# Attention scores in one three-bank PSUM tensor, with one Exp per key tile over both query halves and the semaphore counts rescaled to match

A Trainium2 kernel in raw Bass, reviewed for correctness before it was run.

## The reference

~~~python
import numpy as np
import jax
import jax.numpy as jnp
def _softmax(x, axis=-1):
    return jax.nn.softmax(x, axis=axis)
def _gelu(x):
    return jax.nn.gelu(x, approximate=True)
def _silu(x):
    return jax.nn.silu(x)
def _sigmoid(x):
    return jax.nn.sigmoid(x)
def _layernorm(x, axis=-1, eps=1e-05):
    m = jnp.mean(x, axis=axis, keepdims=True)
    v = jnp.var(x, axis=axis, keepdims=True)
    return (x - m) / jnp.sqrt(v + eps)
def _scatter_add(tgt, idx, src, axis=0):
    return tgt.at[idx].add(src)
def _segment_sum(src, seg, n):
    return jax.ops.segment_sum(src, seg, n)
kernel_name = 'mk_cond_resid_d1_seqx_r2_324d77'
def setup_inputs(seed: int=0):
    np.random.seed(seed)
    _w = jnp.asarray
    def _rec_inputs():
        import jax
        import jax.numpy as jnp
        _rk = jax.random.key(seed)
        x = 7.22e-05 + 1 * jax.random.normal(jax.random.fold_in(_rk, 1), (16, 512, 1024), jnp.float32)
        _lenS = 512 - jax.random.randint(jax.random.fold_in(_rk, 7), (16,), 0, max(1, 512 // 4) + 1, jnp.int32)
        _lenS2 = 512 - jax.random.randint(jax.random.fold_in(_rk, 8), (16,), 0, max(1, 512 // 4) + 1, jnp.int32)
        cond_2048 = jax.random.bernoulli(jax.random.fold_in(_rk, 11), 0.5063, (16, 1024)).astype(jnp.float32)
        return (x, cond_2048)
    x, cond_2048 = _rec_inputs()
    def _L0_cond_setup():
        import jax, jax.numpy as jnp
        import numpy as np
        NH = 8
        NEG = -1e+30
        key = jax.random.key(seed)
        k1, k2, k3, k4 = jax.random.split(key, 4)
        B, D, T = (4, 512, 1024)
        x = jax.random.normal(k1, (B, D, T), dtype=jnp.float32)
        mask = jax.random.randint(k2, (B, T), 0, 2).astype(jnp.float32)
        lim = float(np.sqrt(6.0 / (D + D)))
        Wq = jax.random.uniform(k3, (D, D), dtype=jnp.float32, minval=-lim, maxval=lim)
        Wo = jax.random.uniform(k4, (D, D), dtype=jnp.float32, minval=-lim, maxval=lim)
        return {'x': x, 'mask': mask, 'Wq': Wq, 'Wo': Wo}
    _L0_cond_all = _L0_cond_setup()
    _L0_cond_in = {k: v for k, v in _L0_cond_all.items() if k in ('Wq', 'Wo')}
    del _L0_cond_all
    return {'x': x, 'cond_2048': cond_2048, 'L0_cond_Wq': _L0_cond_in['Wq'], 'L0_cond_Wo': _L0_cond_in['Wo']}
def reference(x, cond_2048, L0_cond_Wq, L0_cond_Wo):
    import jax
    import jax.numpy as jnp
    def _L0_cond_ref(x, mask, Wq, Wo):
        import jax, jax.numpy as jnp
        import numpy as np
        NH = 8
        NEG = -1e+30
        B, D, T = x.shape
        dk = D // NH
        scale = 1.0 / jnp.sqrt(jnp.asarray(dk, x.dtype))
        xt = jnp.transpose(x, (0, 2, 1))
        q = xt @ Wq.T
        qh = q.reshape(B, T, NH, dk).transpose(0, 2, 1, 3)
        scores = scale * jnp.einsum('bhqd,bhkd->bhqk', qh, qh)
        cmask = mask[:, None, None, :]
        rmask = mask[:, None, :, None]
        logits = (scores * cmask + (1.0 - cmask) * NEG) * rmask
        attn = jax.nn.softmax(logits, axis=-1)
        ctx = jnp.einsum('bhqk,bhkd->bhqd', attn, qh)
        ctx = ctx.transpose(0, 2, 1, 3).reshape(B, T, D)
        out = ctx @ Wo.T
        return jnp.transpose(out, (0, 2, 1))
    x = x + _L0_cond_ref(x, cond_2048, L0_cond_Wq, L0_cond_Wo)
    return x
_drawn_inputs = setup_inputs
def setup_inputs(seed=0):
    import zlib
    import numpy as np
    out = dict(_drawn_inputs(seed))
    spreads = {}
    factors = {}
    for name, (base, spread) in spreads.items():
        noise = np.random.default_rng([zlib.crc32(name.encode()), seed]).standard_normal(out[name].shape)
        drawn = base * np.exp(spread * noise) if base else spread * noise
        out[name] = jnp.asarray(drawn.astype(out[name].dtype))
    for name, factor in factors.items():
        out[name] = (out[name] * factor).astype(out[name].dtype)
    return out
~~~

## The kernel before

This version passed the check below.

Parts that the change does not touch are left out, as marked.

~~~python
from contextlib import ExitStack
import concourse.bass as bass
from concourse import mybir
P = 128
F32 = mybir.dt.float32
F32R = mybir.dt.float32r
BF16 = mybir.dt.bfloat16
F16 = mybir.dt.float16
I32 = mybir.dt.int32
ALU = mybir.AluOpType
ACT = mybir.ActivationFunctionType
AX = mybir.AxisListType
HEADS = 8
DK = 64
PAIRS = HEADS // 2
NEG = -1e30
SLOTS = 4
OPA, OPB, OPY, OPX = range(4)
PROJ_AT = [(0, 3), (1, 3), (2, 3), (4, 2), (4, 3), (5, 3), (6, 3), (7, 3)]
V_AT = (0, 1)
XT_AT = [(3, 1), (3, 2), (3, 3), (3, 4), (4, 0)]
OUT_AT = [(1, 2), (1, 4), (2, 0), (2, 2), (2, 3)]
XBAR_AT, W_AT = (7, 1), (7, 3)
MT_AT = 1
RECIPROCAL_AT = [(2, 1), (2, 1), (2, 1), (2, 1)]
SCALE_AT = [(3, 0), (3, 1)]
CTX_HIGH_AT = 4
CTX_LOW_AT = (1, 0)
MASKS_AT, MASKED_AT = (2, 4, 1), (3, 0)
SUM_AT = [(4, 0, 1), (4, 1, 0), (4, 1, 1), (5, 1, 0), (5, 1, 1), (5, 2, 1), (6, 1, 0), (6, 1, 1), (6, 2, 0)]
ADD_W_FROM, SCATTER_TAIL_FROM, GATHER_TAIL_FROM = 0, 5, 17
class Form:
    def __init__(self, name, NT, R, T, NP, NA, split):
        self.name, self.NT, self.R, self.T = name, NT, R, T
        self.C = NT * R
# ... lines 36 to 45 left out
def misc_jobs(form, has_prev, has_next):
    NT = form.NT
# ... lines 48 to 71 left out
TWO_PARTS = ("proj", "out", "w")
LATE = ("proj", "out", "w", "xT")
# ... lines 74 to 76 left out
def pool_jobs(form, has_prev, has_next):
    NT, NTAIL = form.NT, form.NTAIL
# ... lines 79 to 118 left out
def with_banks(form):
# ... lines 120 to 130 left out
    def one_later(two_back):
        return [(name, arg, back - 1) for name, arg, back in two_back]
    def count(table):
        return sum(map(len, table.values()))
    tables = [misc_jobs(form, False, True), misc_jobs(form, True, True), misc_jobs(form, True, False)]
    assert count(tables[1]) % 2 == 0
    front, end = give(front_jobs(form), 0, [None, None])
    at = len(front)
    first, end = give_table(tables[0], at, end)
    at += count(tables[0])
    mid, same_end = give_table(tables[1], at, one_later(end))
    assert same_end == end
    last, end = give_table(tables[2], at, one_later(end))
    tail, _ = give(tail_jobs(form), at + count(tables[2]), one_later(end))
    return front, first, mid, last, tail
def at_least(eng, sem, value):
    if not isinstance(value, int) or value > 0:
# ... lines 148 to 152 left out
def attention_kernel(nc, x_rows, mask_t, wq, wqT, woT, out_rows, B, T, D):
    KD = D // P
    TT = T // P
    forms = [Form("small", 5, 108, T, 8, 2, True), Form("middle", 5, 116, T, 8, 2, True),
             Form("full", 8, 128, T, 2, 1, False)]
    SCALE = float(DK) ** -0.5
    with ExitStack() as ctx:
        def sb(name, shape, dt, stack=ctx):
            return stack.enter_context(nc.sbuf_tensor(name, shape, dt))
        def psum(name, shape, dt):
            return ctx.enter_context(nc.psum_tensor(name, shape, dt))
        def sem(name):
            return ctx.enter_context(nc.semaphore(name))
        ST = [psum(f"scores{i}", [P, 512], F32) for i in range(3)]
        MX = [psum(f"max_scores{i}", [P, 512], F32) for i in range(2)]
        CT = psum("ctx_psum", [P, 512], F32)
        MB = [psum(f"misc{i}", [P, 512], F32) for i in range(2)]
        G = sb("G", [P, KD, D], F32)
        ident = sb("ident", [P, P], F32)
        identR = sb("identR", [P, P], F32R)
        ones64 = sb("ones64", [P, DK], F32)
        tiny = sb("tiny", [P, 1], F32)
        meanT = sb("meanT", [P, P], F32)
        n_all = sb("n_all", [P, B], F32)
        n_max = sb("n_max", [P, 1], F32)
        n_max_i = sb("n_max_i", [P, 1], I32)
        pos = sb("pos", [P, TT, B], F32)
        tokid = sb("tokid", [P, TT, B], F32)
        sems = {n: sem(n) for n in (
            "loaded mask_loaded consts_made iotas_made consts_cast mask_cast counted pos_step pos_done g_made g_kept "
            "place_step onehots_made perm_made idx_made jidx_made ops_cleared").split()}
        loaded, mask_loaded, consts_made, iotas_made, consts_cast, mask_cast, counted, pos_step, pos_done, g_made, \
            g_kept, place_step, onehots_made, perm_made, idx_made, jidx_made, ops_cleared = sems.values()
        s_ready, mx_ready, pv_done = sem("s_ready"), sem("mx_ready"), sem("pv_done")
        xT_ready, xbar_ready, w_ready = sem("xT_ready"), sem("xbar_ready"), sem("w_ready")
        proj_ready, v_ready, mT_ready = sem("proj_ready"), sem("v_ready"), sem("mT_ready")
        l_ready, out_ready = sem("l_ready"), sem("out_ready")
        exp_done, xT_kept, hi_done, v_kept = sem("exp_done"), sem("xT_kept"), sem("hi_done"), sem("v_kept")
        xbar_kept, w_kept, ct_kept = sem("xbar_kept"), sem("w_kept"), sem("ct_kept")
        whi_done, ctx_hi_done = sem("whi_done"), sem("ctx_hi_done")
# ... lines 193 to 296 left out
        def _(sp):
# ... lines 298 to 300 left out
            def body(f, t, plan):
                NT, R = f.NT, f.R
                def copy_operands(s, h):
# ... lines 304 to 306 left out
                    wait_alone(sp, lo_done, s - h % 2 + 2, sp_passed)
                    wait_alone(sp, s_ready, 2 * NT * (s - SLOTS + 1), sp_passed)
                    for op, half, src in ((OPA, 0, hi), (OPA, 1, lo), (OPB, 0, hi), (OPB, 1, hi), (OPY, 0, hi),
                                          (OPX, 0, lo)):
# ... lines 311 to 331 left out
        def _(pool):
            nc.gpsimd.memset(ident[:], 0.0).then_inc(consts_made, 1)
            nc.gpsimd.memset(tri[:], 1.0).then_inc(consts_made, 1)
            nc.gpsimd.memset(ones_b[:], 1.0).then_inc(consts_made, 1)
            nc.gpsimd.memset(ones64[:], 1.0).then_inc(consts_made, 1)
            nc.gpsimd.memset(meanT[:], 1.0 / T).then_inc(consts_made, 1)
            nc.gpsimd.memset(tiny[:], 1e-30).then_inc(consts_made, 1)
            pool.wait_ge(consts_made, 6)
            nc.gpsimd.affine_select(out=ident[:], in_=ident[:], compare_op=ALU.not_equal, fill=1.0, base=0,
                                    pattern=[[-1, P]], channel_multiplier=1).then_inc(consts_made, 1)
            nc.gpsimd.affine_select(out=tri[:], in_=tri[:], compare_op=ALU.is_ge, fill=0.0, base=0,
                                    pattern=[[1, P]], channel_multiplier=-1).then_inc(consts_made, 1)
            nc.gpsimd.iota(tokid_i[:], pattern=[[P, TT], [0, B]], base=0, channel_multiplier=1).then_inc(iotas_made, 1)
            def body(f, t, plan):
                NT, R, NTALL, NTAIL = f.NT, f.R, f.NTALL, f.NTAIL
# ... lines 347 to 350 left out
                def copy_order(b, par, k):
                    copies = NT + (1 if NTAIL else 0)
                    if k == NT:
                        at_least(pool, scattered_tail[par], 8 * NTAIL * (b - par))
                        nc.gpsimd.tensor_copy(t["idx_cur"][:R, par, NT:], t["idx"][:R, b, NT:]).then_inc(idx_copied, 1)
                        wait_alone(pool, idx_copied, copies * b + NT + 1, pool_passed)
                    if k < NT:
                        at_least(pool, scattered[k], 16 * (b - 1))
                        nc.gpsimd.tensor_copy(t["idx_cur"][:R, par, k:k + 1],
                                              t["idx"][:R, b, k:k + 1]).then_inc(idx_copied, 1)
                        wait_alone(pool, idx_copied, copies * b + k + 1, pool_passed)
                def gather(b, par, k):
                    r = f.rows(k)
# ... lines 364 to 367 left out
                def scatter(par, k, done):
                    r = f.rows(k)
                    nc.gpsimd.indirect_dma_start(
                        out=out_rows, in_=t["xg"][:r, par, k, :], in_offset=None,
                        out_offset=bass.IndirectOffsetOnAxis(ap=t["idx_cur"][:r, par, k:k + 1], axis=0),
                    ).then_inc(done, 16)
                def add_w(b, par, i):
                    if i == 0:
                        at_least(pool, w_kept, b + 1)
                        at_least(pool, xsum_step, (NTALL - 1) * (b + 1))
                    r, xk = f.rows(NT + i), t["xg"][:, par, NT + i, :]
                    nc.gpsimd.tensor_tensor(xk[:r], xk[:r], t["w"][:r, par, :], ALU.add).then_inc(tail_added, 1)
                def scatter_tail(b, par, i):
                    if i == 0:
                        wait_alone(pool, tail_added, NTAIL * (b + 1), pool_passed)
                    scatter(par, NT + i, scattered_tail[par])
                def job(name, arg, b, par):
                    if name == "scatter":
                        wait_alone(pool, out_done, NT * (b - 1) + arg + 1, pool_passed)
                        scatter(1 - par, arg, scattered[arg])
                    elif name == "gather":
# ... lines 389 to 391 left out
                    elif name == "add_w":
                        add_w(b, par, arg)
                    elif name == "scatter_tail":
                        scatter_tail(b, par, arg)
                def add_tile(s, h, k):
                    acc, p0 = t["Pacc"][:R, h % f.NA], (NT * h + k) % f.NP
                    if k == 1:
                        at_least(pool, l_ready, s - f.NA + 1)
                        other = t["Pt"][:R, (NT * h) % f.NP]
                    else:
                        pool.wait_ge(pacc_step, (NT - 1) * s + k - 1)
                        other = acc
                    pool.wait_ge(exp_done, 2 * (NT * s + k) + 2)
                    nc.gpsimd.tensor_tensor(acc, other, t["Pt"][:R, p0], ALU.add).then_inc(pacc_step, 1)
                pool.wait_ge(idx_made, 1)
                for k in range(NTALL):
                    if k <= NT:
                        copy_order(0, 0, k)
                    gather(0, 0, k)
                if f.split:
                    for i, (w, name) in enumerate(((wqT_sb, "wqT"), (woT_sb, "woT"))):
                        pool.wait_ge(whi_done, i + 1)
                        nc.gpsimd.tensor_tensor(t[name + "_lo"][:], w[:], t[name + "_hi"][:].bitcast(F32),
                                                ALU.subtract).then_inc(wlo_done, 1)
                pool.wait_ge(idx_made, 2)
                if f.split:
                    pool.wait_ge(wlo_done, 2)
                nc.gpsimd.memset(t["ops"][DK:P, :, OPX, :].bitcast(F32), 0.0).then_inc(ops_cleared, 1)
                nc.gpsimd.memset(t["ops"][DK:P, :, OPY, :].bitcast(F32), 0.0).then_inc(ops_cleared, 1)
                pool.wait_ge(ops_cleared, 2)
                nc.gpsimd.memset(t["ops"][DK:DK + 1, :, OPY, :].bitcast(F32), 1.0).then_inc(ops_cleared, 1)
                def batch(b, par, table, has_prev, has_next):
                    jobs = pool_jobs(f, has_prev, has_next)
# ... lines 425 to 430 left out
                def tail(jobs):
                    for i in range(NT):
                        pool.wait_ge(out_done, NT * (B - 1) + i + 1)
                        scatter((B - 1) % 2, i, scattered[i])
                    for i in range(NT):
                        pool.wait_ge(scattered[i], 16 * B)
                    for par in range(2):
                        at_least(pool, scattered_tail[par], 8 * NTAIL * B)
# ... lines 439 to 441 left out
        def _(act):
            act.wait_ge(consts_made, 8)
            def body(f, t, plan):
                NT, R, C, H = f.NT, f.R, f.C, f.H
# ... lines 446 to 487 left out
                def keep_sums(s, bank):
                    act.wait_ge(l_ready, s + 1)
                    at_least(act, ctx_done, s)
                    nc.scalar.activation(t["rsum"][:], MB[bank][:, 0:H], ACT.Identity,
                                         bias=tiny[:, 0:1]).then_inc(rsum_done, 1)
                def max_row(h, b, s, bank):
                    act.wait_ge(mT_ready, s + 1)
# ... lines 495 to 517 left out
                def batch(b, par, table, has_prev, has_next):
                    for h in range(HEADS):
                        s = HEADS * b + h
                        for k in range(NT):
                            if k == 1 and not f.split and (h > 0 or has_prev):
                                keep_ctx(s - 1, h - 1)
                            n = NT * s + k
                            if h == 0 and k == 0:
                                act.wait_ge(mask_step, 3 * (b + 1))
                            at_least(act, pv_done, n - f.NP + 1)
                            ko, so = k - f.NP, s
                            while ko < 0:
                                ko, so = ko + NT, so - 1
                            at_least(act, pacc_step, (NT - 1) * so + max(ko, 1))
                            for half in range(2):
                                act.wait_ge(s_ready, 2 * n + half + 1)
                                nc.scalar.activation(t["Pt"][:R, (NT * h + k) % f.NP, half, :],
                                                     ST[(2 * (NT * h + k) + half) % 3][:R, 0:H], ACT.Exp,
                                                     bias=t["kbias"][:R, par, k:k + 1],
                                                     scale=SCALE).then_inc(exp_done, 1)
                            for name, arg, bank, before in table[h, k]:
                                if name == "L":
                                    keep_sums(s - 1, bank)
                                elif name == "mT":
                                    max_row(arg, b, s + 1, bank)
                                else:
                                    job(name, arg, bank, b, par)
                            if f.split and k == CTX_HIGH_AT and h % 2 == 0:
                                if h > 0:
                                    ctx_high(b, h // 2 - 1)
                                elif has_prev:
                                    ctx_high(b - 1, PAIRS - 1)
# ... lines 550 to 556 left out
                        ctx_high(B - 1, PAIRS - 1)
                run_batches(act, f, plan, batch, tail)
            fitting_form(act, body)
        @block.vector
        def _(dve):
            dve.wait_ge(mask_loaded, 16)
            nc.vector.tensor_copy(mask_b[:], mask_f[:]).then_inc(mask_cast, 1)
            dve.wait_ge(iotas_made, 1)
            nc.vector.tensor_copy(tokid[:], tokid_i[:]).then_inc(pos_step, 1)
            dve.wait_ge(consts_made, 8)
            nc.vector.tensor_copy(identR[:], ident[:]).then_inc(consts_cast, 1)
            dve.wait_ge(counted, 1)
            nc.vector.tensor_copy(cnt[:].rearrange("p t b -> p (t b)"), ST[0][:, 0:TT * B]).then_inc(pos_step, 1)
            nc.vector.tensor_copy(n_all[:], ST[1][:, 0:B]).then_inc(pos_step, 1)
            dve.wait_ge(pos_step, 3)
            nc.vector.tensor_tensor(behind[:], tokid[:], cnt[:], ALU.subtract).then_inc(pos_step, 1)
            nc.vector.tensor_reduce(n_max[:], n_all[:], AX.X, ALU.max).then_inc(pos_step, 1)
            dve.wait_ge(pos_step, 5)
            nc.vector.tensor_tensor(behind[:], behind[:], n_all[:].unsqueeze(1).to_broadcast([P, TT, B]),
                                    ALU.add).then_inc(pos_step, 1)
            nc.vector.tensor_copy(n_max_i[:], n_max[:]).then_inc(pos_done, 1)
            dve.wait_ge(pos_step, 6)
            nc.vector.scalar_tensor_tensor(out=cnt[:], in0=cnt[:], scalar=-1.0, in1=behind[:], op0=ALU.add,
                                           op1=ALU.subtract).then_inc(pos_step, 1)
            dve.wait_ge(pos_step, 7)
            nc.vector.tensor_tensor(cnt[:], cnt[:], mask_f[:], ALU.mult).then_inc(pos_step, 1)
            dve.wait_ge(pos_step, 8)
            nc.vector.tensor_tensor(pos[:], cnt[:], behind[:], ALU.add).then_inc(pos_done, 1)
            def body(f, t, plan):
                NT, R, C, H, NTALL = f.NT, f.R, f.C, f.H, f.NTALL
# ... lines 587 to 590 left out
                nc.vector.tensor_copy(t["jidx"][:], t["jidx_i"][:]).then_inc(jidx_made, 1)
                nc.vector.tensor_copy(t["boff"][:], t["boff_i"][:]).then_inc(place_step, 1)
                nc.vector.tensor_scalar(t["jh"][:], pos[:], float(R), None, ALU.is_ge).then_inc(place_step, 1)
                chain = 4
# ... lines 595 to 600 left out
                nc.vector.scalar_tensor_tensor(out=t["jl"][:], in0=t["jh"][:], scalar=-float(R), in1=pos[:],
                                               op0=ALU.mult, op1=ALU.add).then_inc(place_step, 1)
                hot_shape = [P, TT * B, NTALL]
                flat = lambda a: a[:].rearrange("p t b -> p (t b)").unsqueeze(2).to_broadcast(hot_shape)
                hot_f = t["hot_tile_f"][:].rearrange("p t b i -> p (t b) i")
# ... lines 606 to 608 left out
                dve.wait_ge(place_step, chain)
                nc.vector.tensor_tensor(t["hot_tile"][:].rearrange("p t b i -> p (t b) i"), hot_f, flat(tokid),
                                        ALU.mult).then_inc(onehots_made, 1)
                nc.vector.tensor_tensor(t["hot_row"][:, :, 0], t["rowno"][:].unsqueeze(1).to_broadcast([P, TT, R]),
                                        t["jl"][:, :, 0].unsqueeze(2).to_broadcast([P, TT, R]),
                                        ALU.is_equal).then_inc(onehots_made, 1)
                for tt in range(TT):
                    nc.vector.tensor_tensor(t["hot_row"][:, tt, 1:], t["rowno"][:].unsqueeze(1).to_broadcast([P, B - 1, R]),
                                            t["jl"][:, tt, 1:].unsqueeze(2).to_broadcast([P, B - 1, R]),
                                            ALU.is_equal).then_inc(onehots_made, 1)
                    if tt == 0:
                        dve.wait_ge(perm_made, 1)
                        nc.vector.tensor_tensor(t["idx"][:R, 0], ST[0][:R, 0:NTALL], t["boff"][:R, 0],
                                                ALU.add).then_inc(idx_made, 1)
                def masks(b, par):
                    n = n_all[:, bass.ds(b, 1)]
                    j = t["jidx"][:, 0:NT]
                    at_least(dve, exp_done, 2 * NT * HEADS * (b - 1))
                    at_least(dve, out_done, NT * (b - 1))
                    nc.vector.tensor_scalar(t["valid"][:, par, :], j, n, None, ALU.is_lt).then_inc(mask_step, 1)
                    nc.vector.tensor_scalar(t["inv"][:, par, :], j, n, None, ALU.is_ge).then_inc(mask_step, 1)
                    nc.vector.tensor_scalar(t["kbias"][:, par, :], j, n, NEG, ALU.is_ge, ALU.mult).then_inc(mask_step, 1)
                    dve.wait_ge(mask_step, 3 * (b + 1))
                def sum_tokens(b, par, k):
                    acc, r = t["xsum"], f.rows(k)
                    if k == 1:
                        for i in range(NT):
                            dve.wait_ge(gathered[i], 16 * (b + 1))
                        at_least(dve, xbar_ready, b)
                        other = t["xg"][:R, par, 0, :]
# ... lines 639 to 644 left out
                def reduce_max(s, h, m):
# ... lines 646 to 648 left out
                    if m == 2 * NT - 1:
                        dve.wait_ge(mx_red, 2 * NT * (s + 1))
                        at_least(dve, mT_ready, s - 1)
                        nc.vector.tensor_reduce(t["mcol"][:R, h % 2, :], t["mxp"][:R, h % 2], AX.X, ALU.max,
                                                negate=True).then_inc(mcol_done, 1)
                def job(name, arg, bank, b, par, s):
                    if name == "proj":
# ... lines 656 to 673 left out
                def ctx_low(b, pair):
                    dve.wait_ge(ctx_hi_done, PAIRS * b + pair + 1)
                    nc.vector.tensor_tensor(t["ctxT_lo"][:, pair, :], t["ctx"][:, pair % 2, :],
                                            t["ctxT"][:, pair, :].bitcast(F32), ALU.subtract).then_inc(ctx_lo_done, 1)
                def scale(s, h, b, par, half):
                    if half == 0:
                        dve.wait_ge(recip_step, 4 * (s + 1))
# ... lines 681 to 692 left out
                    if half == 1:
                        last.then_inc(ctx_done, 1)
                def alone(name, arg, b, par, h):
                    if name == "reciprocal":
                        reciprocal(HEADS * b + h, arg)
                    elif name == "scale":
                        if h < 0:
                            scale(HEADS * b + h, HEADS + h, b - 1, 1 - par, arg)
                        else:
                            scale(HEADS * b + h, h, b, par, arg)
                    elif name == "ctx_low":
                        if h < 0:
# ... lines 705 to 713 left out
                    dve.wait_ge(out_ready, NT * b + k + 1)
                    dve.wait_ge(w_kept, b + 1)
                    at_least(dve, out_done, NT * b + k)
                    nc.vector.scalar_tensor_tensor(out=t["xsum"][:R], in0=MB[bank][:R, 0:D],
                                                   scalar=t["valid"][:R, par, k:k + 1], in1=xk, op0=ALU.mult,
                                                   op1=ALU.add).then_inc(out_step, 1)
                    dve.wait_ge(out_step, NT * b + k + 1)
                    nc.vector.scalar_tensor_tensor(out=xk, in0=t["w"][:R, par, :], scalar=t["inv"][:R, par, k:k + 1],
                                                   in1=t["xsum"][:R], op0=ALU.mult, op1=ALU.add).then_inc(out_done, 1)
                masks(0, 0)
                dve.wait_ge(perm_made, B)
                nc.vector.tensor_tensor(t["idx"][:R, 1:],
                                        ST[2][:R, NTALL:B * NTALL].rearrange("p (b i) -> p b i", b=B - 1),
                                        t["boff"][:R, 1:], ALU.add).then_inc(idx_made, 1)
                quarter = -(-(NTALL - 1) // 4)
                for name, arg, bank, before in plan[0]:
                    if name == "mT":
                        for m in range(2 * NT):
                            reduce_max(0, 0, m)
                    job(name, arg, bank, -1 if name == "xT" else 0, 1 if name == "xT" else 0, 0)
                    if name == "mT":
                        for m in range(2 * NT):
                            reduce_max(1, 1, m)
                    if name == "proj" and arg[0] < 2:
                        first = 1 + (2 * arg[0] + arg[1]) * quarter
# ... lines 739 to 757 left out
                def tail(jobs):
                    for name, arg, bank, before in jobs:
                        job(name, arg, bank, B, B % 2, HEADS * B - 1)
                        if name == "L":
                            for quarter in range(4):
                                alone("reciprocal", quarter, B, B % 2, -1)
                            for half in range(2):
                                alone("scale", half, B, B % 2, -1)
                            if f.split:
                                alone("ctx_low", 0, B, B % 2, -1)
                run_batches(dve, f, plan, batch, tail)
            fitting_form(dve, body)
        @block.tensor
        def _(pe):
            pe.wait_ge(consts_made, 8)
            pe.wait_ge(mask_cast, 1)
            for tt in range(TT):
                for u in range(tt + 1):
                    nc.tensor.matmul(ST[0][:, B * tt:B * tt + B], tri[:] if u == tt else ones_b[:], mask_b[:, u, :],
                                     start=(u == 0), stop=(u == tt))
            for u in range(TT):
                last = nc.tensor.matmul(ST[1][:, 0:B], ones_b[:], mask_b[:, u, :], start=(u == 0), stop=(u == TT - 1))
            last.then_inc(counted, 1)
            def body(f, t, plan):
                NT, R, C, H, NTALL = f.NT, f.R, f.C, f.H, f.NTALL
                def order(b, bank, col):
                    for tt in range(TT):
                        last = nc.tensor.matmul(bank[:R, col], t["hot_row"][:, tt, b, :], t["hot_tile"][:, tt, b, :],
                                                start=(tt == 0), stop=(tt == TT - 1))
                    last.then_inc(perm_made, 1)
                pe.wait_ge(onehots_made, 2)
                order(0, ST[0], slice(0, NTALL))
                pe.wait_ge(loaded, 48)
                for k in range(KD):
                    at_least(pe, g_kept, k - 1)
                    for m in range(KD):
                        last = nc.tensor.matmul(MB[k % 2][:, 0:D], wq_sb[:, m, P * k:P * k + P], woT_sb[:, m, :],
                                                start=(m == 0), stop=(m == KD - 1))
                    last.then_inc(g_made, 1)
                pe.wait_ge(onehots_made, TT + 2)
                group = next(n for n in (5, 3, 2, 1) if (B - 1) % n == 0)
                with pe.Fori(0, (B - 1) // group) as g:
                    for i in range(1, group + 1):
                        order(g * group + i, ST[2], bass.ds((g * group + i) * NTALL, NTALL))
                pe.wait_ge(g_kept, KD)
                def tile_cols(i):
                    return slice(R * i, R * i + R)
                def half_cols(i):
                    return slice(H * i, H * i + H)
                def pair_cols(i):
                    return slice(P * i, P * i + P)
                def max_scores(s, s4, h, m):
                    ops = t["ops"][:, h % SLOTS]
                    if m == 0:
                        pe.wait_ge(dup[h % SLOTS], 96 * (s4 + 1))
                    at_least(pe, mx_red, 2 * NT * s + m - 1)
                    nc.tensor.matmul(MX[m % 2][:R, 0:H], ops[:, OPA, tile_cols(m // 2)], ops[:, OPB, half_cols(m % 2)],
                                     start=True, stop=True).then_inc(mx_ready, 1)
                def scores(s, s2, h, k):
                    ops = t["ops"][:, h % SLOTS]
                    if k == 0:
                        pe.wait_ge(mrow_put[h % 2], 16 * (s2 + 1))
                    banks, count = [], 2 * NT * HEADS
                    for half in range(2):
                        u = 2 * (NT * h + k) + half
                        banks.append(ST[u % 3])
                        last_user = u - 3 if u >= 3 else next(v for v in range(-1, -4, -1) if (count + v - u) % 3 == 0)
                        at_least(pe, exp_done, 2 * NT * (s - h) + last_user + 1)
                        nc.tensor.matmul(banks[half][:R, 0:H], ops[:, OPA, tile_cols(k)], ops[:, OPB, half_cols(half)],
                                         start=True, stop=False)
                    for half in range(2):
                        nc.tensor.matmul(banks[half][:R, 0:H], ops[:, OPY, tile_cols(k)], ops[:, OPX, half_cols(half)],
                                         start=False, stop=True).then_inc(s_ready, 1)
                def times_values(s, p, h, k):
                    if k == 0:
                        at_least(pe, ctx_done if f.split else ct_kept, s)
                        at_least(pe, v_kept, 2 * p + 2)
                    for half in range(2):
                        pe.wait_ge(exp_done, 2 * (NT * s + k) + half + 1)
                        last = nc.tensor.matmul(CT[DK * half:DK * half + DK, 0:H],
                                                t["V"][:R, (h // 2) % 2, k, DK * (h % 2):DK * (h % 2) + DK],
                                                t["Pt"][:R, (NT * h + k) % f.NP, half, :],
                                                start=(k == 0), stop=(k == NT - 1))
                    last.then_inc(pv_done, 1)
                def bank_left(name, arg, b):
                    if name == "xT":
                        at_least(pe, xlo_done if f.split else xT_kept, NT * (b + 1) + arg + 1)
                    elif name == "xbar":
                        at_least(pe, xbar_kept, b + 2)
                    elif name == "w":
                        at_least(pe, w_kept, b + 2)
# ... lines 849 to 856 left out
                    elif name == "out":
                        at_least(pe, out_step, NT * (b - 1) + arg + 1)
                def product(out, left, left_whole, left_at, right, right_whole, right_at, c):
                    if not f.split:
                        return nc.tensor.matmul(out, left_whole[left_at], right_whole[right_at],
                                                start=(c == 0), stop=(c == KD - 1))
                    lefts = [t[n] for n in ((left + "_hi", left + "_lo") if left == "wqT" else (left, left + "_lo"))]
                    rights = [t[n] for n in ((right + "_hi", right + "_lo") if right == "woT" else (right, right + "_lo"))]
                    for i, (a, z) in enumerate(((0, 0), (0, 1), (1, 0))):
                        last = nc.tensor.matmul(out, lefts[a][left_at], rights[z][right_at],
                                                start=(c == 0 and i == 0), stop=(c == KD - 1 and i == 2))
                    return last
                def job(name, arg, bank, before, b, par, s, chunks=range(KD)):
# ... lines 870 to 872 left out
                    if name == "xT":
                        pe.wait_ge(xv_done, NT * (b + 1) + arg + 1)
                        for c in range(KD):
                            last = nc.tensor.transpose(mb[:, R * c:R * c + R], t["xv"][:R, arg % f.NA, P * c:P * c + P],
                                                       ident[:R, :R])
                        last.then_inc(xT_ready, 1)
                    elif name == "xbar":
                        pe.wait_ge(xsum_step, (NTALL - 1) * (b + 2))
                        for c in range(KD):
                            last = nc.tensor.matmul(mb[:, P * c:P * c + P], t["xsum"][:R, P * c:P * c + P], meanT[:R, :],
                                                    start=True, stop=True)
                        last.then_inc(xbar_ready, 1)
                    elif name == "w":
                        if chunks[0] == 0:
# ... lines 887 to 890 left out
                        if c == KD - 1:
                            last.then_inc(w_ready, 1)
                    elif name == "proj":
                        g, half = arg
# ... lines 895 to 899 left out
                        if c == KD - 1:
                            last.then_inc(proj_ready, 1)
                    elif name == "V":
                        g, part = arg
                        pe.wait_ge(lo_done, 2 * (PAIRS * b + g) + 2)
                        for i in range(min(4, NT - 4 * part)):
# ... lines 906 to 908 left out
                            last = nc.tensor.matmul(mb[:R, P * i:P * i + P], t["L"][:, g % 2, cols], identR[:],
                                                    start=False, stop=True)
                        last.then_inc(v_ready, 1)
                    elif name == "mT":
                        pe.wait_ge(mcol_done, s + 1)
                        nc.tensor.transpose(mb[:NT, 0:R], t["mcol"][:R, arg % 2, :], ident[:R, :R]).then_inc(mT_ready, 1)
                    elif name == "L":
                        pe.wait_ge(pacc_step, (NT - 1) * (s + 1))
                        for half in range(2):
                            last = nc.tensor.matmul(mb[DK * half:DK * half + DK, 0:H], ones64[:R, :],
                                                    t["Pacc"][:R, arg % HEADS % f.NA, half, :], start=True, stop=True)
                        last.then_inc(l_ready, 1)
                    elif name == "out":
                        if chunks[0] == 0:
# ... lines 923 to 927 left out
                        if c == KD - 1:
                            last.then_inc(out_ready, 1)
                if f.split:
                    pe.wait_ge(wlo_done, 2)
# ... lines 932 to 979 left out
def kernel(x, cond_2048, L0_cond_Wq, L0_cond_Wo):
# ... lines 981 to 984 left out
    B, D, T = x.shape
# ... lines 986 to 995 left out
    ins = [nc.dram_tensor(n, a.shape, F32, kind="ExternalInput").ap() for n, a in arrays.items()]
    out = nc.dram_tensor("out_rows", (B * T, D), F32, kind="ExternalOutput").ap()
# ... lines 998 to 1001 left out
~~~

## The change

The two Exp activations of each key tile become one instruction that reads two neighbouring PSUM banks, so ScalarE pays its fixed instruction cost once per tile. The three score banks become one tensor `ST` of shape `[P, 3, 512]`. Even tiles use banks 0 and 1, and odd tiles use banks 1 and 2. `exp_done` now counts tiles instead of halves. TensorE fills the bank not shared with the previous tile first, so it can still run ahead of ScalarE.

~~~diff
--- before.py
+++ after.py
@@ -162,9 +162,9 @@
         def psum(name, shape, dt):
             return ctx.enter_context(nc.psum_tensor(name, shape, dt))
         def sem(name):
             return ctx.enter_context(nc.semaphore(name))
-        ST = [psum(f"scores{i}", [P, 512], F32) for i in range(3)]
+        ST = psum("scores", [P, 3, 512], F32)
         MX = [psum(f"max_scores{i}", [P, 512], F32) for i in range(2)]
         CT = psum("ctx_psum", [P, 512], F32)
         MB = [psum(f"misc{i}", [P, 512], F32) for i in range(2)]
         G = sb("G", [P, KD, D], F32)
@@ -400,9 +400,9 @@
                         other = t["Pt"][:R, (NT * h) % f.NP]
                     else:
                         pool.wait_ge(pacc_step, (NT - 1) * s + k - 1)
                         other = acc
-                    pool.wait_ge(exp_done, 2 * (NT * s + k) + 2)
+                    pool.wait_ge(exp_done, NT * s + k + 1)
                     nc.gpsimd.tensor_tensor(acc, other, t["Pt"][:R, p0], ALU.add).then_inc(pacc_step, 1)
                 pool.wait_ge(idx_made, 1)
                 for k in range(NTALL):
                     if k <= NT:
@@ -528,14 +528,12 @@
                             ko, so = k - f.NP, s
                             while ko < 0:
                                 ko, so = ko + NT, so - 1
                             at_least(act, pacc_step, (NT - 1) * so + max(ko, 1))
-                            for half in range(2):
-                                act.wait_ge(s_ready, 2 * n + half + 1)
-                                nc.scalar.activation(t["Pt"][:R, (NT * h + k) % f.NP, half, :],
-                                                     ST[(2 * (NT * h + k) + half) % 3][:R, 0:H], ACT.Exp,
-                                                     bias=t["kbias"][:R, par, k:k + 1],
-                                                     scale=SCALE).then_inc(exp_done, 1)
+                            left = (NT * h + k) % 2
+                            act.wait_ge(s_ready, 2 * n + 2)
+                            nc.scalar.activation(t["Pt"][:R, (NT * h + k) % f.NP], ST[:R, left:left + 2, 0:H], ACT.Exp,
+                                                 bias=t["kbias"][:R, par, k:k + 1], scale=SCALE).then_inc(exp_done, 1)
                             for name, arg, bank, before in table[h, k]:
                                 if name == "L":
                                     keep_sums(s - 1, bank)
                                 elif name == "mT":
@@ -565,10 +563,10 @@
             nc.vector.tensor_copy(tokid[:], tokid_i[:]).then_inc(pos_step, 1)
             dve.wait_ge(consts_made, 8)
             nc.vector.tensor_copy(identR[:], ident[:]).then_inc(consts_cast, 1)
             dve.wait_ge(counted, 1)
-            nc.vector.tensor_copy(cnt[:].rearrange("p t b -> p (t b)"), ST[0][:, 0:TT * B]).then_inc(pos_step, 1)
-            nc.vector.tensor_copy(n_all[:], ST[1][:, 0:B]).then_inc(pos_step, 1)
+            nc.vector.tensor_copy(cnt[:].rearrange("p t b -> p (t b)"), ST[:, 0, 0:TT * B]).then_inc(pos_step, 1)
+            nc.vector.tensor_copy(n_all[:], ST[:, 1, 0:B]).then_inc(pos_step, 1)
             dve.wait_ge(pos_step, 3)
             nc.vector.tensor_tensor(behind[:], tokid[:], cnt[:], ALU.subtract).then_inc(pos_step, 1)
             nc.vector.tensor_reduce(n_max[:], n_all[:], AX.X, ALU.max).then_inc(pos_step, 1)
             dve.wait_ge(pos_step, 5)
@@ -617,14 +615,14 @@
                                             t["jl"][:, tt, 1:].unsqueeze(2).to_broadcast([P, B - 1, R]),
                                             ALU.is_equal).then_inc(onehots_made, 1)
                     if tt == 0:
                         dve.wait_ge(perm_made, 1)
-                        nc.vector.tensor_tensor(t["idx"][:R, 0], ST[0][:R, 0:NTALL], t["boff"][:R, 0],
+                        nc.vector.tensor_tensor(t["idx"][:R, 0], ST[:R, 0, 0:NTALL], t["boff"][:R, 0],
                                                 ALU.add).then_inc(idx_made, 1)
                 def masks(b, par):
                     n = n_all[:, bass.ds(b, 1)]
                     j = t["jidx"][:, 0:NT]
-                    at_least(dve, exp_done, 2 * NT * HEADS * (b - 1))
+                    at_least(dve, exp_done, NT * HEADS * (b - 1))
                     at_least(dve, out_done, NT * (b - 1))
                     nc.vector.tensor_scalar(t["valid"][:, par, :], j, n, None, ALU.is_lt).then_inc(mask_step, 1)
                     nc.vector.tensor_scalar(t["inv"][:, par, :], j, n, None, ALU.is_ge).then_inc(mask_step, 1)
                     nc.vector.tensor_scalar(t["kbias"][:, par, :], j, n, NEG, ALU.is_ge, ALU.mult).then_inc(mask_step, 1)
@@ -722,9 +720,9 @@
                                                    in1=t["xsum"][:R], op0=ALU.mult, op1=ALU.add).then_inc(out_done, 1)
                 masks(0, 0)
                 dve.wait_ge(perm_made, B)
                 nc.vector.tensor_tensor(t["idx"][:R, 1:],
-                                        ST[2][:R, NTALL:B * NTALL].rearrange("p (b i) -> p b i", b=B - 1),
+                                        ST[:R, 2, NTALL:B * NTALL].rearrange("p (b i) -> p b i", b=B - 1),
                                         t["boff"][:R, 1:], ALU.add).then_inc(idx_made, 1)
                 quarter = -(-(NTALL - 1) // 4)
                 for name, arg, bank, before in plan[0]:
                     if name == "mT":
@@ -772,12 +770,12 @@
             pe.wait_ge(consts_made, 8)
             pe.wait_ge(mask_cast, 1)
             for tt in range(TT):
                 for u in range(tt + 1):
-                    nc.tensor.matmul(ST[0][:, B * tt:B * tt + B], tri[:] if u == tt else ones_b[:], mask_b[:, u, :],
+                    nc.tensor.matmul(ST[:, 0, B * tt:B * tt + B], tri[:] if u == tt else ones_b[:], mask_b[:, u, :],
                                      start=(u == 0), stop=(u == tt))
             for u in range(TT):
-                last = nc.tensor.matmul(ST[1][:, 0:B], ones_b[:], mask_b[:, u, :], start=(u == 0), stop=(u == TT - 1))
+                last = nc.tensor.matmul(ST[:, 1, 0:B], ones_b[:], mask_b[:, u, :], start=(u == 0), stop=(u == TT - 1))
             last.then_inc(counted, 1)
             def body(f, t, plan):
                 NT, R, C, H, NTALL = f.NT, f.R, f.C, f.H, f.NTALL
                 def order(b, bank, col):
@@ -785,9 +783,9 @@
                         last = nc.tensor.matmul(bank[:R, col], t["hot_row"][:, tt, b, :], t["hot_tile"][:, tt, b, :],
                                                 start=(tt == 0), stop=(tt == TT - 1))
                     last.then_inc(perm_made, 1)
                 pe.wait_ge(onehots_made, 2)
-                order(0, ST[0], slice(0, NTALL))
+                order(0, ST[:, 0], slice(0, NTALL))
                 pe.wait_ge(loaded, 48)
                 for k in range(KD):
                     at_least(pe, g_kept, k - 1)
                     for m in range(KD):
@@ -797,9 +795,9 @@
                 pe.wait_ge(onehots_made, TT + 2)
                 group = next(n for n in (5, 3, 2, 1) if (B - 1) % n == 0)
                 with pe.Fori(0, (B - 1) // group) as g:
                     for i in range(1, group + 1):
-                        order(g * group + i, ST[2], bass.ds((g * group + i) * NTALL, NTALL))
+                        order(g * group + i, ST[:, 2], bass.ds((g * group + i) * NTALL, NTALL))
                 pe.wait_ge(g_kept, KD)
                 def tile_cols(i):
                     return slice(R * i, R * i + R)
                 def half_cols(i):
@@ -816,25 +814,23 @@
                 def scores(s, s2, h, k):
                     ops = t["ops"][:, h % SLOTS]
                     if k == 0:
                         pe.wait_ge(mrow_put[h % 2], 16 * (s2 + 1))
-                    banks, count = [], 2 * NT * HEADS
-                    for half in range(2):
-                        u = 2 * (NT * h + k) + half
-                        banks.append(ST[u % 3])
-                        last_user = u - 3 if u >= 3 else next(v for v in range(-1, -4, -1) if (count + v - u) % 3 == 0)
-                        at_least(pe, exp_done, 2 * NT * (s - h) + last_user + 1)
-                        nc.tensor.matmul(banks[half][:R, 0:H], ops[:, OPA, tile_cols(k)], ops[:, OPB, half_cols(half)],
-                                         start=True, stop=False)
-                    for half in range(2):
-                        nc.tensor.matmul(banks[half][:R, 0:H], ops[:, OPY, tile_cols(k)], ops[:, OPX, half_cols(half)],
-                                         start=False, stop=True).then_inc(s_ready, 1)
+                    left = (NT * h + k) % 2
+                    order_of_halves = (1, 0) if left else (0, 1)
+                    for i, half in enumerate(order_of_halves):
+                        at_least(pe, exp_done, NT * s + k - 1 + i)
+                        nc.tensor.matmul(ST[:R, left + half, 0:H], ops[:, OPA, tile_cols(k)],
+                                         ops[:, OPB, half_cols(half)], start=True, stop=False)
+                    for half in order_of_halves:
+                        nc.tensor.matmul(ST[:R, left + half, 0:H], ops[:, OPY, tile_cols(k)],
+                                         ops[:, OPX, half_cols(half)], start=False, stop=True).then_inc(s_ready, 1)
                 def times_values(s, p, h, k):
                     if k == 0:
                         at_least(pe, ctx_done if f.split else ct_kept, s)
                         at_least(pe, v_kept, 2 * p + 2)
+                    pe.wait_ge(exp_done, NT * s + k + 1)
                     for half in range(2):
-                        pe.wait_ge(exp_done, 2 * (NT * s + k) + half + 1)
                         last = nc.tensor.matmul(CT[DK * half:DK * half + DK, 0:H],
                                                 t["V"][:R, (h // 2) % 2, k, DK * (h % 2):DK * (h % 2) + DK],
                                                 t["Pt"][:R, (NT * h + k) % f.NP, half, :],
                                                 start=(k == 0), stop=(k == NT - 1))
~~~

## The check

The check is the build for the chip, then a run in the instruction-level simulator with its race detector on. The run must end, and the outputs must be finite and agree with the reference within bounds. The ways it can end:

A. it passes
B. a data race: two accesses to the same memory (SBUF, PSUM or DRAM) that nothing orders, a PSUM bank conflict among them
C. a semaphore race: a wait that different increments can meet, or an increment or clear that is not ordered with a wait and can change what the wait sees
D. deadlock or hang: instructions wait on each other for ever, whether the build finds the cycle, the simulator stops, or the run times out
E. NaN or inf turns up in an output or on the way
F. wrong values: finite, but they differ from the reference by more than the check allows
G. a read of memory that was never written or still holds another tile's data, or an access out of bounds
H. the build refuses the kernel: no space, an operand or instruction that the hardware rules do not allow, or a check of the builder such as low-precision accumulation
I. the chip stops the program with an error

## The review, before the run

Number the tiles n = NT*s + k.

**Bank choice across batches.** `left = (NT * h + k) % 2` restarts each batch. NT*HEADS is 40 or 64, both even, so the parity equals n % 2 throughout. ScalarE and TensorE compute the same `left`.

**Score banks, TensorE write after ScalarE read.** This place deserves the least trust.
- Even n writes bank 0 first, last read by Exp n-2. It then writes bank 1, last read by Exp n-1.
- Odd n takes `(1, 0)`, so bank 2 comes first (last read by n-2) and then bank 1 (read by n-1).
- The wait is `at_least(pe, exp_done, NT * s + k - 1 + i)`. For i=0 the value n-1 means Exps 0..n-2 are done. For i=1 the value n means Exp n-1 is done. Both are exact.
- For n=0 both waits are skipped. For n=1, bank 2 is written with no wait and bank 1 waits for 1.

While ScalarE reads banks 0 and 1, TensorE can only be in bank 2. While ScalarE reads 1 and 2, TensorE can only be in 0. No bank collision arises.

**Score banks, TensorE to ScalarE.** `s_ready` still rises twice per tile. `act.wait_ge(s_ready, 2 * n + 2)` needs both closing matmuls, so the reversed order on odd tiles does not matter. The operand-slot wait on `2 * NT * (s - SLOTS + 1)` counts whole steps and stays right.

**Consumers of `exp_done`.**
- Pool `add_tile` waits for n+1. At k=1 this also covers tile 0, which it reads as `other`.
- `times_values` waits for n+1 before either half.
- `masks` waits for `NT * HEADS * (b - 1)`, which is every Exp through batch b-2, the last user of that `kbias` parity.
- Only ScalarE increments `exp_done`, once per tile and in order, so no wait can be met by the wrong increment.

No other consumer appears in the code shown. A leftover doubled count in an omitted line would hang.

**`Pt` reuse.** The `pv_done` and `pacc_step` guards already counted tiles and stood before both old activations. They cover the merged write.

**Deadlock.** The half of scores n that is written second used to wait for the first half-Exp of tile n-1 (at the first tile of a later batch, for its second half-Exp) and now waits for the whole Exp. Its only added requirement is `s_ready` of 2n, from matmuls TensorE issued earlier. ScalarE's other guards and its table jobs keep their places, so there is no new cycle, even with NP=2.

**Setup use of the banks.**
- Counting, `order(0, ST[:, 0], ...)` and the remaining orders in bank 2 keep their old banks.
- The looped orders wait for `onehots_made` of TT+2. VectorE increments it that far only after reading `ST[:R, 0, 0:NTALL]` at tt=0. Treating the dynamic slice as touching the whole tensor would therefore still find no conflict there.
- The bank 2 read precedes the VectorE reductions that lead to the first scores, as before.

**Shapes.** `t["Pt"][:R, slot]` is already used by Pool as the two halves together, and `ST[:R, left:left + 2, 0:H]` is [R, 2, H]. `left + 2` is at most 3. H is 270, 290 or 512, and exactly those columns are written before the read. Bias and scale were the same for both halves.

**Build.** Each matmul output stays in one bank. PSUM use is still 3+2+1+2 = 8 banks, with `ST` allocated first and so bank-aligned. The Trainium skill's page "Advanced Engine Details and Errata" says trn2 may read several PSUM banks with one instruction. Its ScalarE page gives a 4K free-dimension limit for PSUM, and 1024 fp32 elements fit. A small doubt remains over a dynamic slice taken from the view `ST[:, 2]`, though views are sliced elsewhere, as in `xk[:r]`.

**Numerics.** The values are the same ones, evaluated by one instruction instead of two.

Chances: A 0.88, B 0.03, C 0.01, D 0.03, E 0.005, F 0.01, G 0.01, H 0.02, I 0.005.

Forecast: A.

## The result

The version passed the check. It also gave the right result on a Trainium2 chip.

## Which parts matter

Each of these was run through the same check:

- the change without its part at lines 532 to 570 (from `for half in range(2):`) of the kernel before: was refused by the build ("IndexError: slice (None, Some(108), None) for dimension 0 is out of range [0, 3] for [3, 512] /   line 290, in fitting_form: body(forms[0], tensors[0], plans[0]) /   line 558, in body: run_batches(act, f, plan, batch, tail)")
- the change without its part at lines 820 to 836 (from `banks, count = [], 2 * NT * HEADS`) of the kernel before: was refused by the build ("IndexError: slice (None, Some(108), None) for dimension 0 is out of range [0, 3] for [3, 512] /   line 976, in body: run_batches(pe, f, plan, batch, tail) /   line 278, in run_batches: batch(0, 0, first, False, True)")

## Why

The version passed the check and gave the right result on the chip. What follows is read from the code unless a run is named. Tiles are numbered n = NT*s + k.

**Score banks, write after read.** Exp n reads banks `left` and `left + 1`. Even tiles use 0 and 1, odd tiles 1 and 2, so neighbouring tiles share only bank 1.
- TensorE visits the unshared bank first, through `order_of_halves = (1, 0) if left else (0, 1)`.
- It waits with `at_least(pe, exp_done, NT * s + k - 1 + i)`. For i=0 the value n-1 covers Exp n-2, the last reader of the unshared bank. For i=1 the value n covers Exp n-1, the last reader of bank 1.

The order and the wait belong together. Suppose odd tiles kept the order `(0, 1)`. Bank 1 would then be rewritten under the wait for n-1, which does not cover Exp n-1, the instruction that still has to read it. That would be a data race in bank 1, unless a wait in the lines left out orders the two. Not run.

**Bank parity.** `left = (NT * h + k) % 2` leaves the batch out. NT * HEADS is 40 or 64, so the parity carries over from batch to batch. An odd product would make two tiles at a batch boundary use the same pair of banks, and the wait for i=0 would then be one too low. Not run.

**Score banks, read after write.** `act.wait_ge(s_ready, 2 * n + 2)` needs both closing matmuls of the tile. Keeping `2 * n + 1` would let the two-bank Exp start with one bank unfinished. Not run.

**The rescaled count.** `exp_done` now rises once per tile. `add_tile`, `masks`, `scores` and `times_values` all changed with it. A doubled wait left in `add_tile` would stop the full form, where NP is 2:
- In ScalarE's code the Exp of tile 2 stands before that of tile 3. At s=0, k=2 it waits for `pacc_step` to reach 1.
- Pool gives that increment at k=1, behind a wait that would ask for `exp_done` of 4, which is the Exp of tile 3.

ScalarE would wait for Pool and Pool for ScalarE. Not run.

**`Pt` slots.** The `pv_done` and `pacc_step` guards counted tiles before the change and stood before both halves. They cover the merged write unchanged.

**Merged waits and deadlock.** `times_values` now waits for the whole Exp before its first half. Its `pv_done` already came only after the second half, which needed both Exps, so nothing downstream is released under a new condition. The one wait of the merged Exp n that moved later is for matmuls of `scores` n, whose `exp_done` waits ask for nothing later than Exp n-1; its `pv_done`, `pacc_step` and `mask_step` guards are unchanged.

**What the runs with a part left out show.** Both were refused by the build with "slice (None, Some(108), None) for dimension 0 is out of range [0, 3] for [3, 512]". On a tensor of shape `[P, 3, 512]`, the old `ST[i][:R, 0:H]` takes a partition first, then slices the bank dimension by R = 108. So these two users of `ST` had to change with the allocation. The runs stopped before any wait was exercised, so they say nothing of the semaphore values.

**Not settled.** `fitting_form` selects a form and its lines are left out. The forms hold 540, 580 and 1024 tokens, and a mask probability of 0.5063 over 1024 gives about 518 tokens per batch. A split form probably ran, so the pass may not have executed the full form with NP = 2. No timing is shown, so the gain in speed is open too.

## On a chip

The check's race detector covers PSUM bank conflicts in the simulator; a chip run adds evidence on whether real engine timing ever brings TensorE and ScalarE into one PSUM bank and quadrant together; the Trainium skill's page "PSUM — Partial Sum Buffer" says the hardware raises an error there rather than arbitrating. Here the version was also run on a Trainium2 chip and gave the right result, which speaks against such a meeting in that run, with the form it selected.

## The review in hindsight

The forecast of A was right. The deciding step was the bank trace, "For i=0 the value n-1 means Exps 0..n-2 are done. For i=1 the value n means Exp n-1 is done", joined to the visiting order and to the even NT*HEADS. That closed the riskiest place with numbers, and the rescaled consumers were then checked one by one.

One gap remains, and one claim stays unconfirmed. Of the TensorE waits that became later, the deadlock paragraph weighed the one in `scores`. It did not work through `times_values`, which now waits for the whole Exp before its first matmul. That is harmless, since `pv_done` always followed the second half.

Its "so there is no new cycle, even with NP=2" agrees with the code shown, but the expected token count of about 518 makes it likely that only a split form ran, so the pass may not confirm it.

## What to carry to other kernels

When separate PSUM tensors become one tensor with a bank dimension, every old `X[i][...]` must be rewritten: the two runs with old indexing left in were refused by the build. When two instructions that each signal become one, list every wait on that semaphore and work its new value out in the new unit. Where neighbouring trips share a bank, check the order of the writes together with the wait before each, because engines that meet in one bank and quadrant are not arbitrated by the hardware.
